# A change to a kernel

A Trainium2 kernel in raw Bass. Each change is traced through the code before it is run; then its result is given, and at the end why.

## The inputs

From the reference program:

~~~python
kernel_name = 'mk_adaln_d1_jaxref_r4_e0a3e5'
~~~

The reference program's inputs, by name, type and shape:

~~~text
L0_attn_x: float32 [8, 512, 1024]
L0_attn_w1: float32 [1024, 1024]
L0_attn_w2: float32 [1024, 1024]
L0_attn_b2: float32 [1024]
L0_attn_sparse_mask: float32 [1024, 1024]
L0_ffn_U1: float32 [1024, 256]
L0_ffn_V1: float32 [256, 5504]
L0_ffn_U2: float32 [2752, 256]
L0_ffn_V2: float32 [256, 1024]
L0_ffn_b1: float32 [5504]
L0_ffn_b2: float32 [1024]
L0_c: float32 [8, 1024]
L0_wmod: float32 [1024, 6144]
~~~

## The kernel

This version passes the check below. Parts that the changes do not touch are left out, as marked.

~~~python
from contextlib import ExitStack
import concourse.bass as bass
from concourse import mybir
F32 = mybir.dt.float32
F32R = mybir.dt.float32r
I32 = mybir.dt.int32
ACT = mybir.ActivationFunctionType
ALU = mybir.AluOpType
AX = mybir.AxisListType
P = 128
EPS = 1e-5
GATE_FLOOR = 0.25
def adaln_block(nc, x, w1, w2t, b2, mask, u1, v1, u2, v2, b1_main, b1_tail, b2f, ct, wmod, out):
    NB, TOK, D = x.shape
    FB = D // P
    TT = TOK // P
    R = u1.shape[1]
    RB = R // P
    INTER = u2.shape[0]
    IB = -(-INTER // P)
    HALF = 512
    NH = D // HALF
    width = [min(P, INTER - P * i) for i in range(IB)]
    assert TOK == HALF and IB % 2 == 0 and NB % 2 == 0 and RB == 2
    BAND = 3 * P
    def band_cols(s):
        return max(0, P * (s - 1)), min(D, P * (s + 2))
    off_band = []
# ... lines 29 to 34 left out
    SCALE1, BETA1, GA, SCALE2, BETA2 = 0, FB, 2 * FB, 3 * FB, 4 * FB
    NCOL = 4 * FB + RB
    x_tiles = x.rearrange("b (n p) d -> b p n d", p=P)
    out_tiles = out.rearrange("b (n p) d -> b n p d", p=P)
    x2_dram = nc.dram_tensor("x2_dram", [NB, TOK, D], F32, kind="Internal").ap()
    x2_store = x2_dram.rearrange("b (n p) d -> b p n d", p=P)
    x2_tiles = x2_dram.rearrange("b (n p) d -> b n p d", p=P)
    pt_dram = nc.dram_tensor("pt_dram", [NB, P, 2, RB, TOK], F32, kind="Internal").ap()
    gb_dram = nc.dram_tensor("gb_dram", [NB, 1, D], F32, kind="Internal").ap()
    with ExitStack() as ctx:
        def sem(name):
            return ctx.enter_context(nc.semaphore(name))
        def buf(scope, name, shape, dt=F32):
            return scope.enter_context(nc.sbuf_tensor(name, shape, dt))
        bank = ctx.enter_context(nc.psum_tensor("bank", [P, 8, HALF], F32))
        ident = buf(ctx, "ident", [P, P])
        table = buf(ctx, "table", [P, NB, NCOL])
        b1_sb = buf(ctx, "b1_sb", [P, IB, 2])
        b2_sb = buf(ctx, "b2_sb", [P, FB])
        minus_half = buf(ctx, "minus_half", [P, TT])
        tick = buf(ctx, "tick", [P, 1])
# ... lines 56 to 80 left out
        attn_hi = buf(p01, "attn_hi", [P, FB, D], F32R)
# ... lines 82 to 84 left out
        attn_lo = buf(p01, "attn_lo", [P, FB, D], F32R)
        sh = buf(p01, "sh", [P, 2, FB, NB])
        sh_hi = buf(p01, "sh_hi", [P, 2, FB, NB], F32R)
        sh_lo = buf(p01, "sh_lo", [P, 2, FB, NB], F32R)
# ... lines 89 to 93 left out
        with ExitStack() as p1:
# ... lines 95 to 99 left out
            g = buf(p1, "g", [P, FB, TOK])
            h2_hi = buf(p1, "h2_hi", [P, FB, TOK], F32R)
            h2_lo = buf(p1, "h2_lo", [P, FB, TOK], F32R)
            u1_hi = buf(p1, "u1_hi", [P, FB, R], F32R)
            u1_lo = buf(p1, "u1_lo", [P, FB, R], F32R)
            pt_st = buf(p1, "pt_st", [P, 2, RB, TOK], F32R)
            mod_rows = pt_st[:, 0].bitcast(F32)
        p01.close()
        p2 = ctx
        v1_hi = buf(p2, "v1_hi", [P, RB, 2 * INTER], F32R)
        v1_lo = buf(p2, "v1_lo", [P, RB, 2 * INTER], F32R)
        with ExitStack() as p2a:
            raw = buf(p2a, "raw", [P, 3, RB * HALF])
# ... lines 113 to 133 left out
        dve_step = sem("dve_step")
# ... lines 135 to 140 left out
        dn_mm = sem("dn_mm")
        dn_masked = sem("dn_masked")
        dn_hi = sem("dn_hi")
        dn_lo = sem("dn_lo")
# ... lines 145 to 149 left out
        sh_hi_ready = sem("sh_hi_ready")
        sh_lo_ready = sem("sh_lo_ready")
        gb_turned = sem("gb_turned")
        gb_ready = sem("gb_ready")
        gb_out = sem("gb_out")
        beta_mm = sem("beta_mm")
        table_ready = sem("table_ready")
        u1_in = sem("u1_in")
        u1_hi_ready = sem("u1_hi_ready")
        u1_ready = sem("u1_ready")
        xs_in = sem("xs_in")
        xr_in = [sem("xr_in0"), sem("xr_in1")]
        x2_out = sem("x2_out")
        bn_done = sem("bn_done")
        mv1_ready = sem("mv1_ready")
        mv2_ready = sem("mv2_ready")
        ve_ready = sem("ve_ready")
        rstd1_ready = sem("rstd1_ready")
        rstd2_ready = sem("rstd2_ready")
        n1_ready = sem("n1_ready")
# ... lines 170 to 178 left out
        gelu_done = sem("gelu_done")
# ... lines 180 to 207 left out
        NCHUNK = wmod.shape[1] // HALF
        wm_view = wmod.rearrange("(k p) n -> p k n", p=P)
        SA, CA, GA_KIND, SB, CB, GB_KIND = range(6)
        KINDS = [CA, SA, GA_KIND, CB, SB, GB_KIND]
        WM_PLACE = [0, 1, 2, 0, 1, 0, 1, 0, 1, 0, 3, 3]
        def chunk_cols(q):
            return slice(KINDS[q // 2] * D + q % 2 * HALF, KINDS[q // 2] * D + (q % 2 + 1) * HALF)
        late_chunk = xs[:].rearrange("p n d -> p (n d)").rearrange("p (k c) -> p k c", k=FB)
        def wm_chunk(q):
            return late_chunk if WM_PLACE[q] == 3 else wm_sb[:, WM_PLACE[q]]
        def before(q):
            return [c for c in range(q) if WM_PLACE[c] == WM_PLACE[q]]
        BACK_LAG, T1_LAG = 1, 2
        def at_start(b, early=True):
            return isinstance(b, int) and b == 0 and early
        def turn1(b):
            return 0 if isinstance(b, int) and b == 0 else b * 16 - 8
        def turn2(b):
            return b * 16 + (8 if isinstance(b, int) and b == NB - 1 else 16)
        GROUPS = [(a, min(a + HALF, INTER)) for a in range(0, INTER, HALF)]
# ... lines 228 to 250 left out
        PIECES = len(pieces)
        def raw_part(slot, part):
            _, rows, blocks, n, off, _, _ = part
            return raw[0:rows, slot, off:off + blocks * n].rearrange("p (k n) -> p k n", k=blocks)
        raw_count = []
        seen = [0, 0, 0]
        for m, parts in enumerate(pieces):
            seen[m % 3] += 16 * len(parts)
            raw_count.append(seen[m % 3])
        BAND_ORDER = [6, 7] + list(range(6))
        block = ctx.enter_context(nc.Block())
        @block.sync
        def _(sp):
            sp.dma_start(c_sb[:], ct.rearrange("(k p) b -> p k b", p=P)).then_inc(const_in, 16)
            sp.dma_start(b2_sb[:], b2[:, :]).then_inc(const_in, 16)
            sp.dma_start(b1_sb[:, 0:IB - 1, :], b1_main[:, :, :]).then_inc(const_in, 16)
            sp.dma_start(b1_sb[0:width[-1], IB - 1:IB, :], b1_tail[:, :, :]).then_inc(const_in, 16)
# ... lines 268 to 271 left out
            sp.dma_start(mask_sb[:], mask.rearrange("(k p) t -> p k t", p=P)).then_inc(mask_in, 16)
            def wm_load(q):
                if before(q):
                    sp.wait_ge(mod_mm, before(q)[-1] + 1)
                sp.dma_start(wm_chunk(q), wm_view[:, :, chunk_cols(q)]).then_inc(wm_in[WM_PLACE[q]], 16)
            for q in range(2):
                wm_load(q)
            sp.wait_ge(mod_mm, 1)
            sp.dma_start(xs[:], x_tiles[0]).then_inc(xs_in, 16)
            for q in range(2, 4):
                wm_load(q)
            u1_raw = xr[:, 0:2, :].rearrange("p n d -> p (n d)").rearrange("p (k r) -> p k r", k=FB)
            sp.dma_start(u1_raw, u1.rearrange("(k p) r -> p k r", p=P)).then_inc(u1_in, 16)
            for q in range(4, 6):
                wm_load(q)
            sp.wait_ge(n1_ready, 4)
            sp.dma_start(xs[:], x_tiles[1]).then_inc(xs_in, 16)
            def raw_load(m):
                if m >= 3:
                    sp.wait_ge(w_ready, m - 2)
                for part in pieces[m]:
                    sp.dma_start(raw_part(m % 3, part), part[0]).then_inc(raw_in[m % 3], 16)
            def iteration(b, has_y, has_prev, has_load, chunks=(), weights=False):
                if has_y:
                    if has_prev:
                        sp.wait_ge(x2_out, b * 32)
                    else:
                        sp.wait_ge(u1_ready, 1)
                    for half in range(2):
                        n = slice(half * TT // 2, (half + 1) * TT // 2)
                        sp.dma_start(xr[:, n, :], x_tiles[b, :, n, :]).then_inc(xr_in[half], 16)
                if has_load:
                    sp.wait_ge(n1_ready, b * 4 + 8)
                    sp.dma_start(xs[:], x_tiles[b + 2]).then_inc(xs_in, 16)
                for q in chunks:
                    if q == NCHUNK - 2:
                        sp.wait_ge(n1_ready, NB * 4)
                    wm_load(q)
                if has_y:
                    sp.wait_ge(x2_ready, b * 8 + 4)
                    sp.dma_start(x2_store[b, :, 0:TT // 2, :], xr[:, 0:TT // 2, :]).then_inc(x2_out, 16)
                if has_prev:
                    sp.wait_ge(pt_lo_ready, b * 2)
                    sp.dma_start(pt_dram[b - 1], pt_st[:].bitcast(F32)).then_inc(pt_out, 16)
                if weights:
                    sp.wait_ge(y_done, FB * NB)
                    sp.dma_start(pt[:, 0].bitcast(F32), pt_dram[0]).then_inc(pt_in[0], 16)
                    for m in range(3):
                        raw_load(m)
                if has_y:
                    sp.wait_ge(n2_ready, b * 4 + 4)
                    sp.dma_start(x2_store[b, :, TT // 2:TT, :], xr[:, TT // 2:TT, :]).then_inc(x2_out, 16)
                if weights:
                    for m in range(3, 5):
                        raw_load(m)
            iteration(0, True, False, True, (6, 7, 8, 9))
            with sp.Fori(1, NB - 2) as b:
                iteration(b, True, True, True)
            iteration(NB - 2, True, True, False, (10,))
            iteration(NB - 1, True, True, False, (11,), True)
            sp.wait_ge(pt_lo_ready, 2 * NB)
            sp.dma_start(pt_dram[NB - 1], pt_st[:].bitcast(F32)).then_inc(pt_out, 16)
            sp.wait_ge(gb_ready, 1)
            for k in range(FB):
# ... lines 336 to 345 left out
            def tile_in(b, n):
                sp.dma_start(x2t[:, n % 2, :], x2_tiles[b, n]).then_inc(x2t_in[n % 2], 16)
# ... lines 348 to 371 left out
        def _(pe):
            def three(acc, s_hi, s_lo, m_hi, m_lo, start, stop):
                nc.tensor.matmul(acc, s_hi, m_hi, start=start, stop=False)
                nc.tensor.matmul(acc, s_hi, m_lo, start=False, stop=False)
                return nc.tensor.matmul(acc, s_lo, m_hi, start=False, stop=stop)
            def attn_product(acc, s, a, e):
                for k in range(FB):
                    last = nc.tensor.matmul(acc, w1_sb[:, k, s * P:(s + 1) * P], w2t_sb[:, k, a:e],
                                            start=(k == 0), stop=(k == FB - 1))
                return last
# ... lines 382 to 391 left out
            with nc.tensor.If(dense != 0):
                pe.wait_ge(masked_ready, FB)
                for n, (s, a, e) in enumerate(off_band):
                    if n >= 2:
                        pe.wait_ge(dn_masked, n - 1)
                    attn_product(bank[:, n % 2, 0:e - a], s, a, e).then_inc(dn_mm, 1)
            def mod_product(q, rows_bank):
                pe.wait_ge(wm_in[WM_PLACE[q]], 16 * len(before(q)) + 16)
                if q >= 2:
                    pe.wait_ge(mod_rows_ready, q - 1)
                for k in range(FB):
                    j = k % 4
                    last = nc.tensor.matmul(bank[32 * j:32 * j + 32, rows_bank, :], c_pad[:, k, :],
                                            wm_chunk(q)[:, k, :], start=(k < 4), stop=(k >= 4),
                                            skip_group_check=True)
                last.then_inc(mod_mm, 1)
            def mod_turn(q, turn_bank):
                pe.wait_ge(mod_rows_ready, q + 1)
                if q >= 2:
                    pe.wait_ge(mod_read, q - 1)
                for j in range(4):
                    cols = slice(j * P, (j + 1) * P)
                    last = nc.tensor.transpose(bank[:, turn_bank, cols], mod_rows[:, q % 2, cols], ident[:])
                last.then_inc(mod_turned, 1)
            def mod_pair(q):
                mod_product(q, 6)
                mod_product(q + 1, 7)
                mod_turn(q, 4)
                mod_turn(q + 1, 5)
# ... lines 421 to 428 left out
            def turn(number, k):
                if not (isinstance(number, int) and number < 2):
                    pe.wait_ge(lo_ready, number - 1)
                for n in range(TT):
                    last = nc.tensor.transpose(bank[:, 2 + k % 2, n * P:(n + 1) * P],
                                               nrm[:, n, k * P:(k + 1) * P], ident[:])
                last.then_inc(turned, 1)
            pe.wait_ge(n1_ready, 4)
            for k in range(FB):
                turn(k, k)
                if k == 1:
                    mod_product(2, 6)
                elif k == 3:
                    mod_product(3, 7)
                elif k == 5:
                    mod_turn(2, 4)
            mod_turn(3, 5)
            pe.wait_ge(sh_lo_ready, 1)
            pe.wait_ge(attn_lo_ready, FB)
            for t in range(FB):
                near = [s for s in range(FB) if abs(s - t) <= 1]
                acc = bank[:, 4, t * NB:(t + 1) * NB]
                cols = slice(t * P, (t + 1) * P)
                for s in near:
                    last = three(acc, attn_hi[:, s, cols], attn_lo[:, s, cols], sh_hi[:, 0, s, :], sh_lo[:, 0, s, :],
                                 s == near[0], s == near[-1])
            last.then_inc(beta_mm, 1)
            with nc.tensor.If(dense != 0):
                pe.wait_ge(dn_lo, len(off_band))
                for t in range(FB):
                    far = [s for s in range(FB) if abs(s - t) > 1]
                    acc = bank[:, 5, t * NB:(t + 1) * NB]
                    cols = slice(t * P, (t + 1) * P)
                    for s in far:
                        last = three(acc, attn_hi[:, s, cols], attn_lo[:, s, cols], sh_hi[:, 0, s, :],
                                     sh_lo[:, 0, s, :], s == far[0], s == far[-1])
                last.then_inc(dn_mm, 1)
            def beta2_product():
                pe.wait_ge(sh_lo_ready, 2)
                pe.wait_ge(u1_ready, 1)
                for r in range(RB):
                    acc = bank[:, 6, r * NB:(r + 1) * NB]
                    cols = slice(r * P, (r + 1) * P)
                    for k in range(FB):
                        last = three(acc, u1_hi[:, k, cols], u1_lo[:, k, cols], sh_hi[:, 1, k, :], sh_lo[:, 1, k, :],
                                     k == 0, k == FB - 1)
                last.then_inc(beta_mm, 1)
                pe.wait_ge(table_ready, 2)
            def y(b, t):
                first = turn1(b)
                if not at_start(b, t < 2):
                    pe.wait_ge(gelu_done, b * 8 + t - 1)
                pe.wait_ge(lo_ready, first + min(t + 2, FB))
                near = [s for s in range(FB) if abs(s - t) <= 1]
                far = [s for s in range(FB) if abs(s - t) > 1]
                acc = bank[:, t % 2, :]
                cols = slice(t * P, (t + 1) * P)
                for s in near[:-1]:
                    three(acc, attn_hi[:, s, cols], attn_lo[:, s, cols], h1_hi[:, s, :], h1_lo[:, s, :],
                          s == near[0], False)
                with nc.tensor.If(dense != 0):
                    pe.wait_ge(lo_ready, first + FB)
                    for s in far:
                        three(acc, attn_hi[:, s, cols], attn_lo[:, s, cols], h1_hi[:, s, :], h1_lo[:, s, :],
                              False, False)
                s = near[-1]
                three(acc, attn_hi[:, s, cols], attn_lo[:, s, cols], h1_hi[:, s, :], h1_lo[:, s, :],
                      False, True).then_inc(y_done, 1)
            def turn_back(b, k):
                if not at_start(b, k < 2):
                    pe.wait_ge(x2_ready, b * 8 + k - 1)
                if k == 0:
                    pe.wait_ge(g_ready, b * 8 + 8)
                    if at_start(b):
                        pe.wait_ge(mod_read, 6)
                n = k // 2
                for j in range(4):
                    last = nc.tensor.transpose(bank[:, 4 + k % 2, j * P:(j + 1) * P],
                                               g[:, 4 * (k % 2) + j, n * P:(n + 1) * P], ident[:])
                last.then_inc(back_done, 1)
            def p_product(b, k):
                pe.wait_ge(lo_ready, turn2(b) + k + 1)
                if k == 0 and not at_start(b):
                    pe.wait_ge(pt_lo_ready, b * 2)
                for r in range(RB):
                    cols = slice(r * P, (r + 1) * P)
                    last = three(bank[:, 6 + r, :], u1_hi[:, k, cols], u1_lo[:, k, cols],
                                 h2_hi[:, k, :], h2_lo[:, k, :], k == 0, k == FB - 1)
                if k == FB - 1:
                    last.then_inc(p_done, 1)
            def iteration(b, has_y, has_prev, has_next):
                for t in range(FB):
                    if has_y:
                        y(b, t)
                    if at_start(b, t == 3):
                        pe.wait_ge(table_ready, 1)
                        mod_pair(4)
                    if not has_next and has_y and t in (2, FB - 1):
                        if t == 2:
                            pe.wait_ge(x2_ready, b * 8)
                        q = 10 if t == 2 else 11
                        mod_product(q, 4)
                        mod_turn(q, 5)
                        if t == FB - 1:
                            pe.wait_ge(mod_read, NCHUNK)
                    if has_prev and 3 <= t <= 6:
                        if t == 3:
                            pe.wait_ge(n2_ready, b * 4)
                        for k in (2 * (t - 3), 2 * (t - 3) + 1):
                            turn(turn2(b - 1) + k, k)
                for step in range(FB + T1_LAG):
                    if has_prev and step < FB:
                        p_product(b - 1, step)
                    if has_y and BACK_LAG <= step < FB + BACK_LAG:
                        turn_back(b, step - BACK_LAG)
                    if has_next and step >= T1_LAG:
                        k = step - T1_LAG
                        if k == 0:
                            pe.wait_ge(n1_ready, b * 4 + 8)
                        turn(turn1(b + 1) + k, k)
                if at_start(b):
                    pe.wait_ge(x2_ready, FB)
                    mod_pair(6)
                    mod_pair(8)
                    pe.wait_ge(mod_placed, 10)
                    beta2_product()
            iteration(0, True, False, True)
            with pe.Fori(1, NB - 1) as b:
                iteration(b, True, True, True)
            iteration(NB - 1, True, True, False)
            pe.wait_ge(x2_ready, FB * NB)
            pe.wait_ge(mod_placed, NCHUNK)
            nc.tensor.transpose(bank[0:FB * NB, 4, 0:P], gb_feat[:].rearrange("p k b -> p (k b)"),
                                ident[:]).then_inc(gb_turned, 1)
            iteration(NB, False, True, False)
            def h_product(b, q, i):
# ... lines 565 to 592 left out
            def out_product(b):
# ... lines 594 to 597 left out
                for m in range(TT * NH):
                    n, h = m // NH, m % NH
                    if not at_start(b, m < 2):
                        pe.wait_ge(ffn_sum, b * 8 + max(m - 1, 0))
                    toks, cols = slice(n * P, (n + 1) * P), slice(h * HALF, (h + 1) * HALF)
                    for r in range(RB):
# ... lines 604 to 606 left out
            def batch(b, q, last):
                for i in range(2, IB):
                    h_product(b, q, i)
                    z_product(b, q, i - 2)
                if not last:
                    h_product(b + 1, 1 - q, 0)
                z_product(b, q, IB - 2)
                z_product(b, q, IB - 1)
                if not last:
                    h_product(b + 1, 1 - q, 1)
                out_product(b)
# ... lines 618 to 644 left out
            def shift_hi(v):
                ae.wait_ge(mod_placed, (4, 10)[v])
                nc.scalar.activation(sh_hi[:, v], sh[:, v], ACT.Copy).then_inc(sh_hi_ready, 1)
            def hi(number, k, h_hi, scale):
                ae.wait_ge(turned, number + k + 1)
                nc.scalar.activation(h_hi[:, k, :], bank[:, 2 + k % 2, :], ACT.Copy,
                                     scale=scale[:, k:k + 1]).then_inc(hi_ready, 1)
            def gelu(b, t):
                ae.wait_ge(y_done, b * 8 + t + 1)
                nc.scalar.activation(g[:, t, :], bank[:, t % 2, :], ACT.Gelu,
                                     bias=now_beta[:, t:t + 1]).then_inc(gelu_done, 1)
            def load_now1(b):
                if not at_start(b):
                    ae.wait_ge(lo_ready, turn1(b - 1) + FB)
                    ae.wait_ge(y_done, b * 8)
                nc.scalar.activation(now1[:], table[:, b, SCALE1:SCALE1 + FB], ACT.Copy).then_inc(now1_ready, 1)
                ae.wait_ge(now1_ready, b + 1)
            def iteration(b, has_y, has_prev, has_next):
                def load_ga():
                    nc.scalar.activation(now_ga[:], table[:, b, GA:GA + FB], ACT.Copy).then_inc(now_ga_ready, 1)
                if has_y:
                    if not has_prev:
                        ae.wait_ge(table_ready, 1)
                    else:
                        ae.wait_ge(back_done, b * 8)
                    nc.scalar.activation(now_beta[:], table[:, b, BETA1:BETA1 + FB],
                                         ACT.Copy).then_inc(now_beta_ready, 1)
                    if has_prev:
                        load_ga()
                    ae.wait_ge(now_beta_ready, b + 1)
                for t in range(FB):
                    if has_y:
                        gelu(b, t)
                    if has_y and not has_prev and t == 3:
                        ae.wait_ge(mod_placed, 6)
                        load_ga()
                    if has_prev and 3 <= t <= 6:
                        if t == 3:
                            ae.wait_ge(table_ready, 2)
                            if not at_start(b - 1):
                                ae.wait_ge(pt_lo_ready, b * 2 - 2)
                            nc.scalar.activation(now2[:], table[:, b - 1, SCALE2:SCALE2 + FB + RB],
                                                 ACT.Copy).then_inc(now2_ready, 1)
                            ae.wait_ge(now2_ready, b)
                        for k in (2 * (t - 3), 2 * (t - 3) + 1):
                            hi(turn2(b - 1), k, h2_hi, now2)
                if has_next:
                    load_now1(b + 1)
                for step in range(FB + T1_LAG):
                    if has_next and step >= T1_LAG:
                        hi(turn1(b + 1), step - T1_LAG, h1_hi, now1)
                    if has_prev and step == FB:
                        ae.wait_ge(p_done, b)
                        if not at_start(b - 1):
                            ae.wait_ge(pt_out, b * 16 - 16)
                        for r in range(RB):
                            nc.scalar.activation(pt_st[:, 0, r, :], bank[:, 6 + r, :], ACT.Identity,
                                                 bias=now2[:, FB + r:FB + r + 1]).then_inc(pt_hi_ready, 1)
# ... lines 703 to 714 left out
            def silu(b, q, i):
                w = width[i]
                ae.wait_ge(gate_done, b * IB + i + 1)
                if not at_start(b, i < 2):
                    ae.wait_ge(act_lo_ready, b * IB + i - 1)
                nc.scalar.activation(act[0:w, i % 2, :], bank[0:w, i % 2, :], ACT.Silu,
                                     bias=b1_sb[0:w, i, 0:1]).then_inc(silu_done, 1)
            def act_hi_part(b, q, i):
                w = width[i]
                slot = (q * IB + i) % 4
                ae.wait_ge(act_done, b * IB + i + 1)
                if not at_start(b, i < 4):
                    ae.wait_ge(z_step, b * IB + max(i - 3, 0))
                nc.scalar.activation(act_hi[0:w, slot, :], act[0:w, i % 2, :], ACT.Copy).then_inc(act_hi_ready, 1)
            def batch(b, q, last):
                for i in range(1, IB):
                    silu(b, q, i)
                    act_hi_part(b, q, i - 1)
                if not last:
                    silu(b + 1, 1 - q, 0)
                act_hi_part(b, q, IB - 1)
                ae.wait_ge(z_step, b * IB + IB)
                if not at_start(b):
                    ae.wait_ge(o_mm, b * 8)
                for r in range(RB):
                    nc.scalar.activation(z_hi[:, r, :], bank[:, 4 + r, :], ACT.Copy).then_inc(z_hi_ready, 1)
# ... lines 741 to 747 left out
        def _(dve):
            steps = [0]
            def link(ins):
                steps[0] += 1
                ins.then_inc(dve_step, 1)
                dve.wait_ge(dve_step, steps[0])
# ... lines 754 to 758 left out
            def mask_product(src_bank, s, a, e, ready):
                nc.vector.tensor_tensor(masked[:, s, a:e], bank[:, src_bank, 0:e - a], mask_sb[:, s, a:e],
                                        ALU.mult).then_inc(ready, 1)
            def attn_rest(s, a, e, ready):
                nc.vector.tensor_tensor(attn_lo[:, s, a:e], masked[:, s, a:e], attn_hi[:, s, a:e],
                                        ALU.subtract).then_inc(ready, 1)
# ... lines 765 to 772 left out
            with nc.vector.If(dense != 0):
                dve.wait_ge(attn_lo_ready, FB)
                for n, (s, a, e) in enumerate(off_band):
                    dve.wait_ge(dn_mm, n + 1)
                    mask_product(n % 2, s, a, e, dn_masked)
                    dve.wait_ge(dn_hi, n + 1)
                    attn_rest(s, a, e, dn_lo)
            def clamp_gate(dst):
                v = mod_sum[:]
                nc.vector.tensor_scalar(gate_sign[:], v, 0.0, 2.0, ALU.is_ge, ALU.mult)
                link(nc.vector.scalar_tensor_tensor(gate_size[:], v, -1.0, v, ALU.mult, ALU.max))
                link(nc.vector.tensor_scalar(gate_big[:], gate_size[:], GATE_FLOOR, None, ALU.max))
                return nc.vector.scalar_tensor_tensor(dst, gate_sign[:], -1.0, gate_big[:], ALU.add, ALU.mult)
            def mod_copy(q, rows_bank):
                dve.wait_ge(mod_mm, q + 1)
                if q >= 2:
                    dve.wait_ge(mod_turned, q - 1)
                nc.vector.tensor_copy(mod_rows[:, q % 2, :], bank[:, rows_bank, :]).then_inc(mod_rows_ready, 1)
            def mod_place(q, turn_bank):
                kind, j0 = KINDS[q // 2], q % 2 * 4
                dve.wait_ge(mod_turned, q + 1)
                if q >= 1:
                    dve.wait_ge(mod_placed, q)
                parts = bank[:, turn_bank, :].rearrange("p (k j c) -> p k c j", k=4, j=4)[:, :, 0:NB, :]
                nc.vector.tensor_reduce(mod_sum[:], parts, AX.X, ALU.add).then_inc(mod_read, 1)
                dve.wait_ge(mod_read, q + 1)
                if kind in (SA, SB):
                    last = nc.vector.tensor_copy(sh[:, kind // 3, j0:j0 + 4, :], mod_sum[:])
                elif kind in (CA, CB):
                    base = {CA: SCALE1, CB: SCALE2}[kind] + j0
                    last = nc.vector.tensor_scalar(table[:, :, base:base + 4].rearrange("p b j -> p j b"), mod_sum[:],
                                                   1.0, None, ALU.add)
                elif kind == GA_KIND:
                    last = clamp_gate(table[:, :, GA + j0:GA + j0 + 4].rearrange("p b j -> p j b"))
                else:
                    last = clamp_gate(gb_feat[:, j0:j0 + 4, :])
                last.then_inc(mod_placed, 1)
            def mod_pair(q):
                mod_copy(q, 6)
                mod_copy(q + 1, 7)
                mod_place(q, 4)
                mod_place(q + 1, 5)
            def shift_lo(v):
                dve.wait_ge(sh_hi_ready, v + 1)
                nc.vector.tensor_tensor(sh_lo[:, v], sh[:, v], sh_hi[:, v], ALU.subtract).then_inc(sh_lo_ready, 1)
            def stats1(b, halves):
                for m in halves:
                    if m == 0:
                        dve.wait_ge(xs_in, b * 16 + 16)
                    n, h = m // NH, m % NH
                    nc.vector.bn_stats(bn1[:, n, h, :], xs[:, n, h * HALF:(h + 1) * HALF]).then_inc(bn_done, 1)
            def aggregate(bn, mv, n, count, ready):
                if count is not None:
                    dve.wait_ge(bn_done, count)
                    nc.vector.memset(tick[:], 0.0)
                nc.vector.bn_aggr(mv[:, n, :], bn[:, n, :, :].rearrange("p h s -> p (h s)")).then_inc(ready, 1)
            def normalise(src, mv, rstd, ready):
                for n in range(TT):
                    nc.vector.tensor_scalar(nrm[:, n, :], src[:, n, :], mv[:, n, 0:1], rstd[:, n:n + 1],
                                            ALU.subtract, ALU.mult).then_inc(ready, 1)
            def beta2():
                dve.wait_ge(beta_mm, 2)
                for r in range(RB):
                    last = nc.vector.tensor_copy(table[:, :, BETA2 + r], bank[:, 6, r * NB:(r + 1) * NB])
                last.then_inc(table_ready, 1)
            mod_pair(0)
            stats1(0, range(TT * NH))
            for n in range(TT):
                aggregate(bn1, mv1, n, 8 if n == 0 else None, mv1_ready)
            dve.wait_ge(rstd1_ready, 1)
            normalise(xs, mv1, rstd1, n1_ready)
            def lo(number, k, h_hi, h_lo, scale):
                dve.wait_ge(hi_ready, number + k + 1)
                nc.vector.scalar_tensor_tensor(h_lo[:, k, :], bank[:, 2 + k % 2, :], scale[:, k:k + 1],
                                               h_hi[:, k, :], ALU.mult, ALU.subtract).then_inc(lo_ready, 1)
            def iteration(b, has_y, has_prev, has_next):
                if at_start(b):
                    mod_pair(4)
                if has_prev:
                    dve.wait_ge(rstd2_ready, b)
                    dve.wait_ge(turned, turn2(NB - 1) if isinstance(b, int) and b == NB else turn1(b) + FB)
                    normalise(xr, mv2, rstd2, n2_ready)
                for part, halves in enumerate(((0, 1, 2), (3, 4), (5, 6), (7,), ())):
                    if has_y and not has_next and part in (0, 4):
                        if part == 0:
                            dve.wait_ge(pt_out, b * 16 - 16)
                        q = 10 if part == 0 else 11
                        mod_copy(q, 4)
                        mod_place(q, 5)
                    if has_next:
                        stats1(b + 1, halves)
                    if has_next and part == 3:
                        for n in range(TT):
                            aggregate(bn1, mv1, n, b * 16 + 16 if n == 0 else None, mv1_ready)
                    if has_prev and part < 4:
                        for k in (2 * part, 2 * part + 1):
                            lo(turn2(b - 1), k, h2_hi, h2_lo, now2)
                if has_next:
                    dve.wait_ge(rstd1_ready, b + 2)
                    dve.wait_ge(turned, turn2(b - 1) + FB if has_prev else FB)
                    normalise(xs, mv1, rstd1, n1_ready)
                for step in range(FB + T1_LAG):
                    k = step - BACK_LAG
                    if has_y and 0 <= k < FB:
                        n, h = k // NH, k % NH
                        dve.wait_ge(back_done, b * 8 + k + 1)
                        if k % 4 == 0:
                            dve.wait_ge(xr_in[k // 4], b * 16 + 16)
                        half = xr[:, n, h * HALF:(h + 1) * HALF]
                        nc.vector.tensor_tensor(half, bank[:, 4 + h, :], half, ALU.add).then_inc(x2_ready, 1)
                    if has_next and step >= T1_LAG:
                        lo(turn1(b + 1), step - T1_LAG, h1_hi, h1_lo, now1)
                    if has_y and 0 <= k < FB:
                        dve.wait_ge(x2_ready, b * 8 + k + 1)
                        nc.vector.bn_stats(bn2[:, n, h, :], half).then_inc(bn_done, 1)
                        if h == 1:
                            after = b * 16 + 16 if has_next else b * 16 + 8
                            aggregate(bn2, mv2, n, after + k + 1, mv2_ready)
                    if has_prev and step == FB:
                        for r in range(RB):
                            dve.wait_ge(pt_hi_ready, b * 2 - 1 + r)
                            nc.vector.scalar_tensor_tensor(pt_st[:, 1, r, :], bank[:, 6 + r, :],
                                                           now2[:, FB + r:FB + r + 1], pt_st[:, 0, r, :],
                                                           ALU.add, ALU.subtract).then_inc(pt_lo_ready, 1)
                if at_start(b):
                    mod_pair(6)
                    mod_pair(8)
                    shift_lo(1)
                    beta2()
            for k in range(FB):
                lo(0, k, h1_hi, h1_lo, now1)
                if k == 1:
                    mod_copy(2, 6)
                elif k == 3:
                    mod_copy(3, 7)
                elif k == 5:
                    mod_place(2, 4)
            mod_place(3, 5)
            shift_lo(0)
            dve.wait_ge(beta_mm, 1)
            for t in range(FB):
                nc.vector.tensor_scalar(table[:, :, BETA1 + t], bank[:, 4, t * NB:(t + 1) * NB], b2_sb[:, t:t + 1],
                                        None, ALU.add).then_inc(dve_step, 1)
            steps[0] += FB
            dve.wait_ge(dve_step, steps[0])
            with nc.vector.If(dense != 0):
                dve.wait_ge(dn_mm, len(off_band) + 1)
                for t in range(FB):
                    nc.vector.tensor_tensor(table[:, :, BETA1 + t], bank[:, 5, t * NB:(t + 1) * NB],
                                            table[:, :, BETA1 + t], ALU.add).then_inc(dn_lo, 1)
                dve.wait_ge(dn_lo, len(off_band) + FB)
            nc.vector.memset(tick[:], 0.0).then_inc(table_ready, 1)
            iteration(0, True, False, True)
            with dve.Fori(1, NB - 1) as b:
                iteration(b, True, True, True)
            iteration(NB - 1, True, True, False)
            dve.wait_ge(gb_turned, 1)
            nc.vector.tensor_copy(gb_rows[:], bank[0:FB * NB, 4, 0:P]).then_inc(gb_ready, 1)
            iteration(NB, False, True, False)
            def multiply(b, q, i):
                w = width[i]
                dve.wait_ge(up_done, b * IB + i + 1)
                dve.wait_ge(silu_done, b * IB + i + 1)
                nc.vector.scalar_tensor_tensor(act[0:w, i % 2, :], bank[0:w, 2 + i % 2, :], b1_sb[0:w, i, 1:2],
                                               act[0:w, i % 2, :], ALU.add, ALU.mult).then_inc(act_done, 1)
            def act_lo_part(b, q, i):
                w = width[i]
                slot = (q * IB + i) % 4
                dve.wait_ge(act_hi_ready, b * IB + i + 1)
                nc.vector.tensor_tensor(act_lo[0:w, slot, :], act[0:w, i % 2, :], act_hi[0:w, slot, :],
                                        ALU.subtract).then_inc(act_lo_ready, 1)
            def batch(b, q, last):
# ... lines 945 to 956 left out
                for m in range(TT * NH):
                    cols = slice((m % NH) * HALF, (m % NH + 1) * HALF)
                    dve.wait_ge(o_mm, b * 8 + m + 1)
                    if not at_start(b, m < 2):
                        dve.wait_ge(out_ready, b * 8 + max(m - 1, 0))
                    nc.vector.tensor_tensor(ffn[:, m % 2, :], bank[:, 6 + m % 2, :], b2f_bc[:, cols],
                                            ALU.add).then_inc(ffn_sum, 1)
                    if m == 0:
                        dve.wait_ge(gb_in, b * 16 + 16)
# ... lines 966 to 991 left out
            def rstd(mv, ve, dst, mv_ready, count, ve_count, ready):
                pool.wait_ge(mv_ready, count)
                nc.gpsimd.tensor_tensor(ve[:], mv[:, :, 1], eps[:], ALU.add).then_inc(ve_ready, 1)
                pool.wait_ge(ve_ready, ve_count)
                nc.gpsimd.tensor_tensor(dst[:], ve[:], minus_half[:], ALU.pow).then_inc(ready, 1)
            def gate(b, t):
                if t == 0:
                    pool.wait_ge(now_ga_ready, b + 1)
                pool.wait_ge(gelu_done, b * 8 + t + 1)
                nc.gpsimd.tensor_tensor(g[:, t, :], g[:, t, :], now_ga[:, t:t + 1].to_broadcast([P, TOK]),
                                        ALU.mult).then_inc(g_ready, 1)
# ... lines 1003 to 1010 left out
            def iteration(b, has_next):
                for t in range(5):
                    gate(b, t)
                if has_next:
                    rstd(mv1, ve1, rstd1, mv1_ready, b * 4 + 8, b * 2 + 2, rstd1_ready)
                for t in range(5, FB):
                    gate(b, t)
                rstd(mv2, ve2, rstd2, mv2_ready, b * 4 + 4, b * 2 + 3 if has_next else b * 2 + 2, rstd2_ready)
# ... lines 1019 to 1039 left out
            def residual(b):
                for m in range(TT * NH):
                    n, h = m // NH, m % NH
                    half = x2t[:, n % 2, h * HALF:(h + 1) * HALF]
                    if h == 0:
                        pool.wait_ge(x2t_in[n % 2], b * 32 + 16 * (n // 2) + 16)
                    pool.wait_ge(ffn_ready, b * 8 + m + 1)
                    nc.gpsimd.tensor_tensor(half, ffn[:, m % 2, :], half, ALU.add).then_inc(out_ready, 1)
            with pool.Fori(0, NB) as b:
                residual(b)
_NAMES = ["x", "w1", "w2t", "b2", "mask", "u1", "v1", "u2", "v2", "b1_main", "b1_tail", "b2f", "ct", "wmod"]
def kernel(**inputs):
# ... lines 1052 to 1054 left out
    def get(name):
        return np.asarray(inputs["L0_" + name])
# ... lines 1057 to 1078 left out
    for name in _NAMES:
        a = np.ascontiguousarray(laid[name])
        arrays[f"in_{name}"] = a
        args.append(nc.dram_tensor(f"in_{name}", a.shape, mybir.dt.from_np(a.dtype), kind="ExternalInput").ap())
    out = nc.dram_tensor("out", laid["x"].shape, F32, kind="ExternalOutput").ap()
# ... lines 1084 to 1087 left out
~~~

## The check

Each version is built for the chip and then run in the instruction-level simulator with its race detector on. The run must end, and the outputs must be finite and agree with the reference within bounds. A version can fail by a data race, a semaphore race, a deadlock, NaN or inf, wrong values, a read of memory that it has not written, or a refusal by the build. The simulator fills memory that was never written with NaN and refuses most reads of bytes that still belong to an earlier tile.

## Change 1, to the kernel above

~~~diff
--- before.py
+++ after.py
@@ -103,6 +103,7 @@
             u1_hi = buf(p1, "u1_hi", [P, FB, R], F32R)
             u1_lo = buf(p1, "u1_lo", [P, FB, R], F32R)
             pt_st = buf(p1, "pt_st", [P, 2, RB, TOK], F32R)
+            beta_rows = pt_st[0:NB, 1].bitcast(F32)
             mod_rows = pt_st[:, 0].bitcast(F32)
         p01.close()
         p2 = ctx
@@ -153,11 +154,14 @@
         gb_ready = sem("gb_ready")
         gb_out = sem("gb_out")
         beta_mm = sem("beta_mm")
+        beta_rows_ready = sem("beta_rows_ready")
+        beta_turned = sem("beta_turned")
         table_ready = sem("table_ready")
         u1_in = sem("u1_in")
         u1_hi_ready = sem("u1_hi_ready")
         u1_ready = sem("u1_ready")
         xs_in = sem("xs_in")
+        xs_first = sem("xs_first")
         xr_in = [sem("xr_in0"), sem("xr_in1")]
         x2_out = sem("x2_out")
         bn_done = sem("bn_done")
@@ -277,7 +281,8 @@
             for q in range(2):
                 wm_load(q)
             sp.wait_ge(mod_mm, 1)
-            sp.dma_start(xs[:], x_tiles[0]).then_inc(xs_in, 16)
+            sp.dma_start(xs[:, 0:TT // 2, :], x_tiles[0, :, 0:TT // 2, :]).then_inc(xs_first, 16)
+            sp.dma_start(xs[:, TT // 2:TT, :], x_tiles[0, :, TT // 2:TT, :]).then_inc(xs_in, 16)
             for q in range(2, 4):
                 wm_load(q)
             u1_raw = xr[:, 0:2, :].rearrange("p n d -> p (n d)").rearrange("p (k r) -> p k r", k=FB)
@@ -300,13 +305,16 @@
                     for half in range(2):
                         n = slice(half * TT // 2, (half + 1) * TT // 2)
                         sp.dma_start(xr[:, n, :], x_tiles[b, :, n, :]).then_inc(xr_in[half], 16)
-                if has_load:
-                    sp.wait_ge(n1_ready, b * 4 + 8)
-                    sp.dma_start(xs[:], x_tiles[b + 2]).then_inc(xs_in, 16)
                 for q in chunks:
                     if q == NCHUNK - 2:
                         sp.wait_ge(n1_ready, NB * 4)
                     wm_load(q)
+                if has_load:
+                    sp.wait_ge(n1_ready, b * 4 + 8)
+                    sp.dma_start(xs[:], x_tiles[b + 2]).then_inc(xs_in, 16)
+                if at_start(b):
+                    wm_load(8)
+                    wm_load(9)
                 if has_y:
                     sp.wait_ge(x2_ready, b * 8 + 4)
                     sp.dma_start(x2_store[b, :, 0:TT // 2, :], xr[:, 0:TT // 2, :]).then_inc(x2_out, 16)
@@ -324,7 +332,7 @@
                 if weights:
                     for m in range(3, 5):
                         raw_load(m)
-            iteration(0, True, False, True, (6, 7, 8, 9))
+            iteration(0, True, False, True, (6, 7))
             with sp.Fori(1, NB - 2) as b:
                 iteration(b, True, True, True)
             iteration(NB - 2, True, True, False, (10,))
@@ -443,41 +451,53 @@
                 elif k == 5:
                     mod_turn(2, 4)
             mod_turn(3, 5)
+            def shift_product(v, acc, w_hi, w_lo, s, start, stop):
+                nc.tensor.matmul(acc, sh_hi[:, v, s, :], w_hi, start=start, stop=False, skip_group_check=True)
+                nc.tensor.matmul(acc, sh_hi[:, v, s, :], w_lo, start=False, stop=False, skip_group_check=True)
+                return nc.tensor.matmul(acc, sh_lo[:, v, s, :], w_hi, start=False, stop=stop, skip_group_check=True)
+            def attn_shift(s, a, e, start, stop):
+                h = a // HALF
+                return shift_product(0, bank[0:NB, h, a - h * HALF:e - h * HALF], attn_hi[:, s, a:e],
+                                     attn_lo[:, s, a:e], s, start, stop)
+            def by_bank(parts):
+                return [(s, max(a, h * HALF), min(e, (h + 1) * HALF)) for h in range(NH) for s, a, e in parts
+                        if max(a, h * HALF) < min(e, (h + 1) * HALF)]
             pe.wait_ge(sh_lo_ready, 1)
             pe.wait_ge(attn_lo_ready, FB)
-            for t in range(FB):
-                near = [s for s in range(FB) if abs(s - t) <= 1]
-                acc = bank[:, 4, t * NB:(t + 1) * NB]
-                cols = slice(t * P, (t + 1) * P)
-                for s in near:
-                    last = three(acc, attn_hi[:, s, cols], attn_lo[:, s, cols], sh_hi[:, 0, s, :], sh_lo[:, 0, s, :],
-                                 s == near[0], s == near[-1])
-            last.then_inc(beta_mm, 1)
+            near = by_bank([(s, *band_cols(s)) for s in range(FB)])
+            for h in range(NH):
+                of_bank = [part for part in near if part[1] // HALF == h]
+                for part in of_bank[:-1]:
+                    attn_shift(*part, part == of_bank[0], False)
             with nc.tensor.If(dense != 0):
                 pe.wait_ge(dn_lo, len(off_band))
-                for t in range(FB):
-                    far = [s for s in range(FB) if abs(s - t) > 1]
-                    acc = bank[:, 5, t * NB:(t + 1) * NB]
-                    cols = slice(t * P, (t + 1) * P)
-                    for s in far:
-                        last = three(acc, attn_hi[:, s, cols], attn_lo[:, s, cols], sh_hi[:, 0, s, :],
-                                     sh_lo[:, 0, s, :], s == far[0], s == far[-1])
-                last.then_inc(dn_mm, 1)
+                for part in by_bank(off_band):
+                    attn_shift(*part, False, False)
+            for h in range(NH):
+                part = [part for part in near if part[1] // HALF == h][-1]
+                last = attn_shift(*part, False, True)
+            last.then_inc(beta_mm, 1)
             def beta2_product():
                 pe.wait_ge(sh_lo_ready, 2)
                 pe.wait_ge(u1_ready, 1)
-                for r in range(RB):
-                    acc = bank[:, 6, r * NB:(r + 1) * NB]
-                    cols = slice(r * P, (r + 1) * P)
-                    for k in range(FB):
-                        last = three(acc, u1_hi[:, k, cols], u1_lo[:, k, cols], sh_hi[:, 1, k, :], sh_lo[:, 1, k, :],
-                                     k == 0, k == FB - 1)
+                for k in range(FB):
+                    last = shift_product(1, bank[0:NB, 6, 0:R], u1_hi[:, k, :], u1_lo[:, k, :], k,
+                                         k == 0, k == FB - 1)
                 last.then_inc(beta_mm, 1)
-                pe.wait_ge(table_ready, 2)
+            def beta_turn(v, turn_bank, blocks):
+                pe.wait_ge(beta_rows_ready, v + 1)
+                for t in range(blocks):
+                    last = nc.tensor.transpose(bank[:, turn_bank, t * NB:(t + 1) * NB],
+                                               beta_rows[:, t // 4, t % 4 * P:(t % 4 + 1) * P], ident[0:NB, 0:NB])
+                last.then_inc(beta_turned, 1)
+            mod_pair(4)
+            beta_turn(0, 2, FB)
             def y(b, t):
                 first = turn1(b)
                 if not at_start(b, t < 2):
                     pe.wait_ge(gelu_done, b * 8 + t - 1)
+                elif t == 0:
+                    pe.wait_ge(beta_rows_ready, 1)
                 pe.wait_ge(lo_ready, first + min(t + 2, FB))
                 near = [s for s in range(FB) if abs(s - t) <= 1]
                 far = [s for s in range(FB) if abs(s - t) > 1]
@@ -520,9 +540,8 @@
                 for t in range(FB):
                     if has_y:
                         y(b, t)
-                    if at_start(b, t == 3):
-                        pe.wait_ge(table_ready, 1)
-                        mod_pair(4)
+                    if at_start(b - 1, t == 1):
+                        beta_turn(1, 7, RB)
                     if not has_next and has_y and t in (2, FB - 1):
                         if t == 2:
                             pe.wait_ge(x2_ready, b * 8)
@@ -536,8 +555,16 @@
                             pe.wait_ge(n2_ready, b * 4)
                         for k in (2 * (t - 3), 2 * (t - 3) + 1):
                             turn(turn2(b - 1) + k, k)
+                if at_start(b):
+                    mod_product(6, 6)
+                    mod_product(7, 7)
+                    pe.wait_ge(gelu_done, FB)
+                    mod_turn(6, 0)
+                    mod_turn(7, 1)
                 for step in range(FB + T1_LAG):
                     if has_prev and step < FB:
+                        if at_start(b - 1, step == 0):
+                            pe.wait_ge(table_ready, 2)
                         p_product(b - 1, step)
                     if has_y and BACK_LAG <= step < FB + BACK_LAG:
                         turn_back(b, step - BACK_LAG)
@@ -548,7 +575,6 @@
                         turn(turn1(b + 1) + k, k)
                 if at_start(b):
                     pe.wait_ge(x2_ready, FB)
-                    mod_pair(6)
                     mod_pair(8)
                     pe.wait_ge(mod_placed, 10)
                     beta2_product()
@@ -817,7 +843,9 @@
                 nc.vector.tensor_tensor(sh_lo[:, v], sh[:, v], sh_hi[:, v], ALU.subtract).then_inc(sh_lo_ready, 1)
             def stats1(b, halves):
                 for m in halves:
-                    if m == 0:
+                    if at_start(b, m == 0):
+                        dve.wait_ge(xs_first, 16)
+                    if m == (TT if at_start(b) else 0):
                         dve.wait_ge(xs_in, b * 16 + 16)
                     n, h = m // NH, m % NH
                     nc.vector.bn_stats(bn1[:, n, h, :], xs[:, n, h * HALF:(h + 1) * HALF]).then_inc(bn_done, 1)
@@ -830,11 +858,14 @@
                 for n in range(TT):
                     nc.vector.tensor_scalar(nrm[:, n, :], src[:, n, :], mv[:, n, 0:1], rstd[:, n:n + 1],
                                             ALU.subtract, ALU.mult).then_inc(ready, 1)
-            def beta2():
+            def beta2_rows():
                 dve.wait_ge(beta_mm, 2)
-                for r in range(RB):
-                    last = nc.vector.tensor_copy(table[:, :, BETA2 + r], bank[:, 6, r * NB:(r + 1) * NB])
-                last.then_inc(table_ready, 1)
+                nc.vector.tensor_copy(beta_rows[:, 0, 0:R], bank[0:NB, 6, 0:R]).then_inc(beta_rows_ready, 1)
+            def beta2_place():
+                dve.wait_ge(beta_turned, 2)
+                nc.vector.tensor_copy(table[:, :, BETA2:BETA2 + RB].rearrange("p b r -> p r b"),
+                                      bank[:, 7, 0:RB * NB].rearrange("p (r b) -> p r b", r=RB))\
+                    .then_inc(table_ready, 1)
             mod_pair(0)
             stats1(0, range(TT * NH))
             for n in range(TT):
@@ -846,8 +877,8 @@
                 nc.vector.scalar_tensor_tensor(h_lo[:, k, :], bank[:, 2 + k % 2, :], scale[:, k:k + 1],
                                                h_hi[:, k, :], ALU.mult, ALU.subtract).then_inc(lo_ready, 1)
             def iteration(b, has_y, has_prev, has_next):
-                if at_start(b):
-                    mod_pair(4)
+                if at_start(b - 1):
+                    beta2_place()
                 if has_prev:
                     dve.wait_ge(rstd2_ready, b)
                     dve.wait_ge(turned, turn2(NB - 1) if isinstance(b, int) and b == NB else turn1(b) + FB)
@@ -871,6 +902,11 @@
                     dve.wait_ge(rstd1_ready, b + 2)
                     dve.wait_ge(turned, turn2(b - 1) + FB if has_prev else FB)
                     normalise(xs, mv1, rstd1, n1_ready)
+                if at_start(b):
+                    mod_copy(6, 6)
+                    mod_copy(7, 7)
+                    mod_place(6, 0)
+                    mod_place(7, 1)
                 for step in range(FB + T1_LAG):
                     k = step - BACK_LAG
                     if has_y and 0 <= k < FB:
@@ -895,10 +931,9 @@
                                                            now2[:, FB + r:FB + r + 1], pt_st[:, 0, r, :],
                                                            ALU.add, ALU.subtract).then_inc(pt_lo_ready, 1)
                 if at_start(b):
-                    mod_pair(6)
                     mod_pair(8)
                     shift_lo(1)
-                    beta2()
+                    beta2_rows()
             for k in range(FB):
                 lo(0, k, h1_hi, h1_lo, now1)
                 if k == 1:
@@ -910,18 +945,12 @@
             mod_place(3, 5)
             shift_lo(0)
             dve.wait_ge(beta_mm, 1)
-            for t in range(FB):
-                nc.vector.tensor_scalar(table[:, :, BETA1 + t], bank[:, 4, t * NB:(t + 1) * NB], b2_sb[:, t:t + 1],
-                                        None, ALU.add).then_inc(dve_step, 1)
-            steps[0] += FB
-            dve.wait_ge(dve_step, steps[0])
-            with nc.vector.If(dense != 0):
-                dve.wait_ge(dn_mm, len(off_band) + 1)
-                for t in range(FB):
-                    nc.vector.tensor_tensor(table[:, :, BETA1 + t], bank[:, 5, t * NB:(t + 1) * NB],
-                                            table[:, :, BETA1 + t], ALU.add).then_inc(dn_lo, 1)
-                dve.wait_ge(dn_lo, len(off_band) + FB)
-            nc.vector.memset(tick[:], 0.0).then_inc(table_ready, 1)
+            nc.vector.tensor_copy(beta_rows, bank[0:NB, 0:NH, :]).then_inc(beta_rows_ready, 1)
+            mod_pair(4)
+            dve.wait_ge(beta_turned, 1)
+            nc.vector.tensor_tensor(table[:, :, BETA1:BETA1 + FB].rearrange("p b t -> p t b"),
+                                    bank[:, 2, 0:FB * NB].rearrange("p (t b) -> p t b", t=FB),
+                                    b2_sb[:].unsqueeze(2).to_broadcast([P, FB, NB]), ALU.add).then_inc(table_ready, 1)
             iteration(0, True, False, True)
             with dve.Fori(1, NB - 1) as b:
                 iteration(b, True, True, True)
~~~

### Trace

Step 1. Hunks, in order.
- Buffers: `beta_rows = pt_st[0:NB, 1].bitcast(F32)`, shape [NB, 2, 512], beside `mod_rows` in `pt_st[:, 0]`.
- Semaphores: `beta_rows_ready`, `beta_turned`, `xs_first`.
- Sync: the first `xs` load splits in halves; in trip 0 chunks 6 and 7 precede the `xs` load, and 8 and 9 follow it.
- PE: `shift_product` and `attn_shift` write rows in banks 0 and 1; the block on bank 4 (near), bank 5 (dense) and the `dn_mm` increment go; `beta2_product` fills bank 6 rows and loses its `table_ready` wait; `beta_turn` is added; `mod_pair(4)` moves ahead of trip 0; `y` gains a wait; chunks 6 and 7 turn in banks 0 and 1; `beta_turn(1, 7, RB)` and a `table_ready` wait sit under `at_start(b - 1, ...)`.
- DVE: `stats1` waits on the halves; `beta2` becomes `beta2_rows` and `beta2_place`; chunks 4, 5, 6 and 7 move; the BETA1 table is written by one `tensor_tensor` from bank 2.

Step 2. Split load. `xs_first` reaches 16 for n = 0, 1. In `stats1(0, ...)`, m = 0 waits for it and m = TT = 4 (n = 2) waits `xs_in` 16. Trip b = 1 in DVE waits `xs_in` 32, which the load of `x_tiles[1]` supplies. `xs_first` has one DMA, and each later `xs_in` load waits for `n1_ready`, which DVE raises after its wait for the earlier `xs_in` count, so no partial count from another DMA fills in. Closed.

Step 3. Chunk order on sync. `before(6)` is [1, 4], so the wait is `mod_mm` 5; `before(7)` is [0, 3, 5], a wait of 6. PE issues products 4 and 5 before trip 0, needing `mod_rows_ready` 3 and 4, given by copies 2 and 3. `before(8)` is [1, 4, 6], a wait of 7, met by `mod_product(6, 6)` after the eight `y` of trip 0. The preceding `n1_ready` 8 comes from DVE's normalise, which precedes its `mod_copy(6, 6)`. That normalise needs `rstd1_ready` 2 and `turned` 8, neither depending on chunk 6. No cycle.

Step 4. Do the new row products in banks 0 and 1 keep their sums? FB = 8 follows from `BAND_ORDER` and the `b * 8` counts. Bank 0 near parts are s = 0 (0:256), 1 (0:384), 2 (128:512), 3 (256:512), 4 (384:512). Only the first has start. The Trainium skill's PSUM page states that `first_mm` clears the bank's bits in the written quadrants, and a later write overwrites where clear and adds where set. Bank 1 begins with its own start. Dense parts add with no start before the two final parts. The sum is right.

Step 5. Could those writes hit dense rows still to be masked? The DVE dense block comes before `shift_lo(0)`, whose increment PE awaits as `sh_lo_ready` 1. Each mask read is followed by a `dn_hi` wait that comes from its result. Closed.

Step 6. First rows. DVE waits `beta_mm` 1, copies banks 0 and 1 to `beta_rows`, and gives `beta_rows_ready` 1. PE runs `mod_pair(4)`, then `beta_turn(0, 2, 8)` transposes [NB, 128] blocks with `ident[0:NB, 0:NB]` into bank 2. DVE had finished `lo` 0 to 7 on banks 2 and 3 before that copy. `y(0, 0)` writes bank 0 only after `beta_rows_ready` 1. DVE adds `b2_sb` after `beta_turned` 1 and raises `table_ready` to 1. The second input is SBUF and the first PSUM, so only one PSUM tensor is read. ACT's wait for 1 in trip 0 is met.

Step 7. Is the `mod_pair(4)` placement balanced? PE: products 4, 5, turns 4, 5, then `beta_turn(0)`. DVE: copies 4, 5, places 4, 5, then the `beta_turned` wait. Turns 4 and 5 wait `mod_read` 3 and 4, protecting banks 4 and 5. Consistent.

Step 8. Chunks 6 and 7. PE's products wait `mod_rows_ready` 5 and 6; it then waits `gelu_done` 8, so banks 0 and 1 have been read. Turns need `mod_rows_ready` 7 and 8, `mod_read` 5 and 6. DVE copies and places in the same order. `mod_pair(8)` needs `mod_rows_ready` 7 and 8, reached. `shift_lo(1)` then waits `sh_hi_ready` 2, from `mod_placed` 10. `beta2_product` gives `beta_mm` 2; `beta2_rows` gives `beta_rows_ready` 2. Trip 0 ends cleanly on these lines.

Step 9. Who emits `beta_turn(1, 7, RB)`? Its condition is `at_start(b - 1, t == 1)`, and `at_start` returns `isinstance(b, int) and b == 0 and early`. The PE calls are `iteration(0, ...)`, `with pe.Fori(1, NB - 1) as b: iteration(b, ...)`, `iteration(NB - 1, ...)`, `iteration(NB, ...)`. With 0 the argument is -1. Inside Fori, b is a loop value, not a Python int; `turn1` and `turn2` test for exactly that difference. The last two give NB - 2 and NB - 1; NB is even, and sync calls iterations 0 and NB - 2 as separate trips, so NB is at least 4. None gives 0. The transpose is never emitted.

Step 10. The same test guards `beta2_place()` in DVE, with `dve.Fori(1, NB - 1)` and the same calls. It is never emitted either. The PE wait `table_ready` 2 under `at_start(b - 1, step == 0)` vanishes too.

Step 11. Who else raises `table_ready` to 2? The removed `beta2()` did, in trip 0. Printed increments now are the BETA1 `tensor_tensor` (1) and `beta2_place`. ACT in a trip with `has_prev`, t == 3, still has an unconditional `ae.wait_ge(table_ready, 2)` before `now2`. At trip 1 the semaphore is 1 and stays 1.

Step 12. What follows: ACT never produces `now2` nor `hi` for h2, and stops giving `gelu_done` after t = 3 of trip 1. PE blocks on later `y`, DVE on `hi_ready`, pool on `gelu_done`, sync on `n2_ready` or `x2_ready`. The ACT loop call is among the left-out lines; even an integer 1 there would not add the missing DVE increment. Does wrong BETA2 data come earlier? No: it is read only after this wait.

Step 13. Weighing: the prologue and trip 0 hold in the printed lines. The missing second `table_ready` increment is certain whenever Fori yields a loop value, and nothing found is met before it. The forecast is a hang in trip 1, with ACT waiting for `table_ready` 2. The residual doubt is whether Fori's value could satisfy the integer test.

Verdict before the run: it deadlocks (chance of passing: 10 in 100).

### Result

The version deadlocked.

~~~text
DeadlockException: Deadlock detected!
simulate(): machine quiescent with 16 timeline(s) still parked — deadlock:
  The program has branches, so an instruction said to be still to come may never run.
  Core 0: ACT is stuck at I-4702 (Activation, kernel.py:712): table_ready (Sem141) is 1 and must be >= 2. Everything found on this core that adds to it has run; DVE I-5877 (TensorTensor, kernel.py:951) is the last in program order.
  Core 0: SP is stuck at I-7367 (FusedRegOps, just before kernel.py:314): n1_ready (Sem156) is 8 and must be >= 12. DVE I-6073 (TensorScalarPtr, kernel.py:859) would add 1, but comes 28 instructions after I-6027, where DVE is stuck; 3 more instructions w
~~~

## Trying a fix

Steps 9 to 12 found it: ACT's `table_ready` is 1 and must be 2, because `at_start(b - 1)` never sees integer 0 on PE or DVE. Issuing trip 1 as `iteration(1, True, True, True)` on both supplies `beta_turn`, `beta2_place` and the `table_ready` 2 wait.

~~~diff
--- before.py
+++ after.py
@@ -580,5 +580,6 @@
                     beta2_product()
             iteration(0, True, False, True)
-            with pe.Fori(1, NB - 1) as b:
+            iteration(1, True, True, True)
+            with pe.Fori(2, NB - 1) as b:
                 iteration(b, True, True, True)
             iteration(NB - 1, True, True, False)
@@ -953,5 +954,6 @@
                                     b2_sb[:].unsqueeze(2).to_broadcast([P, FB, NB]), ALU.add).then_inc(table_ready, 1)
             iteration(0, True, False, True)
-            with dve.Fori(1, NB - 1) as b:
+            iteration(1, True, True, True)
+            with dve.Fori(2, NB - 1) as b:
                 iteration(b, True, True, True)
             iteration(NB - 1, True, True, False)
~~~

PE reaches `beta_turn(1, 7, RB)` after `y(1, 1)`, which needs only `gelu_done` 8 and `lo_ready` 11 from trip 0, so DVE's leading wait for `beta_turned` 2 closes no cycle. `beta2_place` then gives `table_ready` 2, and PE waits for it before `p_product` rewrites banks 6 and 7. With integer 1, the other counts keep their values. The risk is the newly executed layout of `beta2_place`, or a later race that the hang hid; neither shows in the printed lines. Chance of passing: 88 in 100.

The patched version passed the check.

The run confirms that the version with trip 1 issued apart passes; it was not run on a chip. The patch cures the fault: the transpose and the BETA2 copy are now emitted. It takes back no part of the change and only adds some code. "needs only `gelu_done` 8 and `lo_ready` 11" is false where `dense` is set: `y` then waits `lo_ready` 16, also from trip 0. Both calls could instead end trip 0, which would take back their move into trip 1 (not run).

## Why change 1 failed

A Python test such as `isinstance(b, int)` is decided while the program is written out, once for the whole body of a `Fori`, so code under it is either in every trip or in none. `at_start` defines that test. Before the change the protection was that `beta2()` stood under `at_start(b)` in `iteration(0, ...)`, a call that does pass an integer.

By the code a chip would hang too (not run): nothing emitted adds the second increment, and the skill page on hangs lists an unsatisfiable semaphore wait as a cause.

The trace in hindsight. The forecast was right. Steps 9 to 11 decided it, and they hold. The message and the passing run of the patched version settle the doubt in step 13 about whether the loop value could pass the test. PE's missing transpose follows from the same test and is not in the message. Step 12 is false in two details of the follow-on stalls. It put sync on `n2_ready` or `x2_ready`, but in trip 1 sync first waits `n1_ready` 12 before loading `xs`, as the message reports. It put PE on a later `y`, but by the code PE stops earlier, after `y` for t = 4, where `turn` for k = 2 waits `lo_ready` 17 and the h2 `lo` parts never run. Neither detail changes the forecast. Step 2 places the wait for `xs_in` 32 in DVE's trip 1, but it belongs to `stats1(1, ...)`, which DVE issues in trip 0; the wait is met all the same. Step 12 also touched the left-out ACT loop call without resting on it, and named DVE's block as on `hi_ready`; the message gives DVE's stuck instruction I-6027 but not the semaphore, so that detail is likely only. The trace named no second fault, and the patched version showed none under the check.

To carry over. When a one-off step is moved from an unrolled first trip into a later one under a Python test such as `isinstance(b, int)`, check that some call passes that int; a trip inside a `Fori` that yields a loop value, not a Python int, fails the test and silently drops the step with its increments.
